# A change to a kernel

A Trainium2 kernel in raw Bass. Each change is traced through the code before it is run; then its result is given, and at the end why.

## The inputs

The reference program's inputs, by name, type and shape:

~~~text
x: float32 [1250, 512]
src: int32 [20000]
dst: int32 [20000]
edge_attr_4: float32 [20000, 4]
edge_attr_8: float32 [20000, 8]
L0_gnn_Wq: float32 [512, 512]
L0_gnn_Wk: float32 [512, 512]
L0_gnn_Wv: float32 [512, 512]
L0_gnn_Wo: float32 [512, 512]
L0_gnn_ln1_g: float32 [512]
L0_gnn_ln1_b: float32 [512]
L0_gnn_ln2_g: float32 [512]
L0_gnn_ln2_b: float32 [512]
L0_gnn_W1: float32 [512, 256]
L0_gnn_b1: float32 [256]
L0_gnn_W2: float32 [256, 512]
L0_gnn_b2: float32 [512]
L0_ffn_gate_w: float32 [8, 512]
L0_ffn_gate_b: float32 [8]
L0_ffn_w1: float32 [8, 512, 2048]
L0_ffn_b1: float32 [8, 2048]
L0_ffn_w2: float32 [8, 2048, 512]
L0_ffn_b2: float32 [8, 512]
L1_gnn_W_up0: float32 [128, 128]
L1_gnn_W_up1: float32 [128, 128]
L1_gnn_W_mlp1: float32 [8, 64]
L1_gnn_W_mlp2: float32 [64, 64]
L1_gnn_W_mlp3: float32 [64, 64]
L1_gnn_W_mlp4: float32 [64, 512]
L1_gnn_W_out0: float32 [256, 128]
L1_gnn_W_out1: float32 [256, 128]
L1_ffn_Wr_sp: float32 [512, 8]
L1_ffn_br_sp: float32 [8]
L1_ffn_Wr_fq: float32 [512, 8]
L1_ffn_br_fq: float32 [8]
L1_ffn_Ws1: float32 [512, 256]
L1_ffn_bs1: float32 [256]
L1_ffn_Ws2: float32 [256, 512]
L1_ffn_bs2: float32 [512]
L1_ffn_W1_sp: float32 [8, 512, 256]
L1_ffn_b1_sp: float32 [8, 256]
L1_ffn_W2_sp: float32 [8, 256, 512]
L1_ffn_b2_sp: float32 [8, 512]
L1_ffn_W1_fq: float32 [8, 512, 256]
L1_ffn_b1_fq: float32 [8, 256]
L1_ffn_W2_fq: float32 [8, 256, 512]
L1_ffn_b2_fq: float32 [8, 512]
~~~

## The kernel

This version passes the check below. Parts that the changes do not touch are left out, as marked.

~~~python
import math
from contextlib import ExitStack
import concourse.bass as bass
from concourse import mybir
F32 = mybir.dt.float32
F16 = mybir.dt.float16
F32R = mybir.dt.float32r
I32 = mybir.dt.int32
U32 = mybir.dt.uint32
ALU = mybir.AluOpType
ACT = mybir.ActivationFunctionType
X_AXIS = mybir.AxisListType.X
NODES, DIM, EDGES = 1250, 512, 20000
P = 125
TILES = NODES // P
KC = DIM // 128
HEADS, DK = 8, 64
LANES, EPP = 128, 2
HALFB, BLOCKS, REGIONS, REGION, CRING = 64, 2 * TILES, 4, 1024, 8
EMAIN = EDGES // LANES
ETAIL = EDGES - EMAIN * LANES
ECOLS = EMAIN + 1
FILLS = 4
BATCH = 16
GROUP = LANES * EPP
GROUPS = (EDGES + BLOCKS * (GROUP - 1)) // GROUP
GROUPS += GROUPS % 2
ETILES = GROUPS * EPP
SLOTS = ETILES * LANES
QUADS = -(-GROUPS // 4)
EHID = 64
ECHUNKS = -(-ETILES // 8)
REC = 16
EPS = 1e-5
CHUNKS = [(0, 512), (512, 512), (1024, NODES - 1024)]
# ... lines 36 to 41 stand in the diff
FF1 = 256
TT1 = (NODES + EXPERTS * (LANES - 1)) // LANES
TT1 += TT1 % 2
ROWS1 = TT1 * LANES
BANKS = ("sp", "fq")
SILU_2MOM = 1.679177
MUL = 128
class Chain:
    def __init__(self, engine, done):
        self.engine, self.done, self.n = engine, done, 0
    def __call__(self, instruction):
        instruction.then_inc(self.done, 1)
        self.n += 1
        self.engine.wait_ge(self.done, self.n)
def gnn_moe_gnn_moe(nc, I, out):
    top = ExitStack()
    used = {}
    def fresh(name):
        used[name] = used.get(name, 0) + 1
        return name if used[name] == 1 else f"{name}_{used[name]}"
    def tile_in(stack):
        return lambda name, shape, dt=F32: stack.enter_context(nc.sbuf_tensor(fresh(name), shape, dt))
    def bank_in(stack):
        return lambda name, shape, dt=F32: stack.enter_context(nc.psum_tensor(fresh(name), shape, dt))
    finished = []
    def sems_in(stack):
        def allocate(*names):
            handles = [nc.alloc_semaphore(name=fresh(n)) for n in names]
            stack.callback(finished.extend, handles)
            return handles
        return allocate
# ... lines 73 to 84 left out
    xin0 = dram("xin0", (EXPERTS * ROWS0 + 2 * NODES, DIM))
# ... lines 86 to 88 left out
    with top:
        sb = tile_in(top)
        X = sb("X", [P, TILES, DIM])
        FT = sb("FT", [128, KC, NODES])
        ident = sb("ident", [128, 128])
        ones = sb("ones", [128, 128])
        before = sb("before", [128, 128])
        earlier = sb("earlier", [128, 128])
        zeros = sb("zeros", [128, DIM])
# ... lines 98 to 102 left out
        def front(KT, V):
            with ExitStack() as st:
# ... lines 105 to 111 left out
                stats_done, root_done, applied, turned, turned_moved = sems_in(st)(
# ... lines 113 to 121 left out
                ge, oh, cum, again = (sb("ge", [LANES, BLOCKS + 1, ECOLS], F16), sb("oh", [LANES, BLOCKS, ECOLS], F16),
                                      sb("cum", [LANES, BLOCKS, ECOLS], F16), sb("again", [LANES, BLOCKS, ECOLS], F16))
                tmp = sb("tmp", [LANES, BLOCKS, ECOLS])
                rows, base, grp = sb("rows", [LANES, BLOCKS]), sb("base", [LANES, BLOCKS]), sb("grp", [LANES, BLOCKS])
# ... lines 126 to 133 left out
                W = [sb(f"Wqkv{i}", [128, KC, DIM]) for i in range(3)]
# ... lines 135 to 143 left out
                with nc.Block() as block:
# ... lines 145 to 171 left out
                    def _(pool):
# ... lines 173 to 185 left out
                        nc.gpsimd.affine_select(out=before[:], in_=before[:], compare_op=ALU.is_ge, fill=1.0,
                                                base=0, pattern=[[-1, 128]], channel_multiplier=1)
                        nc.gpsimd.affine_select(out=ident[:], in_=ident[:], compare_op=ALU.not_equal, fill=1.0,
                                                base=0, pattern=[[-1, 128]], channel_multiplier=1)
                        nc.gpsimd.affine_select(out=earlier[:], in_=earlier[:], compare_op=ALU.is_ge, fill=1.0,
                                                base=0, pattern=[[1, 128]], channel_multiplier=-1).then_inc(consts, 1)
# ... lines 192 to 347 left out
        def layer_norm(src, dst, gain=None, shift=None, add_to=None, turned_to=None, chunks=None, pool_work=None):
# ... lines 349 to 400 left out
        def turning(stack, src, dst, chunks, ready=None):
            chunks = chunks or [lambda t, k=k: src[:, t, 128 * k:128 * (k + 1)] for k in range(KC)]
            ps = bank_in(stack)("ps", [128, 4, 512])
            turned, moved = sems_in(stack)("turned", "moved")
# ... lines 405 to 547 left out
                S = sb("S", [P, 2, NODES])
# ... lines 549 to 626 left out
                        def step(r, par, h, earlier, after):
                            i = 2 * r + par
                            n = HEADS * i + h
                            if after >= 2:
                                pe.wait_ge(masked, n + 2)
                                ahead = (HEADS * par + h + 2) // HEADS
                                scores(ahead % 2, (h + 2) % HEADS, r + 1 + ahead // 2)
                            if earlier >= 2:
                                if h % 2 == 0:
                                    pe.wait_ge(copied, 2 * n)
                                if h == 2:
                                    pe.wait_ge(normed, i + 1)
                                values(par if h >= 2 else 1 - par, (h // 2 - 1) % PAIRS, h % 2)
                                if h == 1:
                                    spread_inverse(1 - par, i)
                            if after >= 1:
                                pe.wait_ge(copied, 2 * (n + 1))
                                pe.wait_ge(probs_ready, n + 2)
                                turn((h + 1) % HEADS)
# ... lines 646 to 688 left out
                        def step(r, par, h, earlier, after):
                            i = 2 * r + par
                            n = HEADS * i + h
                            if after >= 2:
                                dve.wait_ge(turned, 2 * (n + 1))
                                ahead = (HEADS * par + h + 2) // HEADS
                                mask(n + 2, ahead % 2, (h + 2) % HEADS, r + 1 + ahead // 2)
                            if h == 1 and earlier >= 2:
                                normalise(i - 1, 1 - par)
                            if after >= 1:
                                if earlier >= 3:
                                    dve.wait_ge(valued, pairs_before(r, par, h))
                                copy(n + 1, h + 1)
                            if h == 3 and i + 1 < TILES:
                                deepen(i + 1)
                            if h == HEADS - 1:
                                dve.wait_ge(probs_ready, n + 1)
                                nc.vector.reciprocal(rz[:], z[:, par, :]).then_inc(inverse, 1)
                                nc.vector.tensor_scalar(has[:], mx[:, par, h:h + 1], 1e20, None, ALU.is_lt).then_inc(inverse, 1)
                                dve.wait_ge(inverse, 3 * i + 2)
                                nc.vector.tensor_scalar(rz_wide[:], rz[:].unsqueeze(2).to_broadcast([P, HEADS, DK]),
                                                        has[:], None, ALU.mult).then_inc(inverse, 1)
# ... lines 711 to 733 left out
                        def step(r, par, h, earlier, after):
                            n = 2 * HEADS * r + HEADS * par + h
                            if h == 1 and earlier >= 2:
                                lift(2 * r + par - 1, 1 - par)
                            if after >= 2:
                                ahead = (HEADS * par + h + 2) // HEADS
                                exp(n + 2, ahead % 2, (h + 2) % HEADS)
                            if after >= 1:
                                if earlier >= 3:
                                    act.wait_ge(valued, pairs_before(r, par, h))
                                copy(n + 1, h + 1)
# ... lines 745 to 1016 left out
        def node_major_product(srcT, weights, k_chunks, dst, bias=None, add=None, pool_work=None):
            with ExitStack() as st:
                sb, pb = tile_in(st), bank_in(st)
                loaded, done, moved = sems_in(st)("w_loaded", "product_done", "product_moved")
                W = sb("Wnm", [128, k_chunks, DIM])
# ... lines 1022 to 1054 left out
        def feature_major_layer(srcT, weights, bias, dstT, m_chunks, function, sync_work=None, pool_work=None):
            with ExitStack() as st:
                sb, pb = tile_in(st), bank_in(st)
                loaded, turned, bias_ready, done, moved = sems_in(st)(
                    "w_loaded", "bias_turned", "bias_ready", "product_done", "product_moved")
                W = sb("Wfm", [128, KC, m_chunks * 128])
# ... lines 1061 to 1094 left out
        def gate(srcT, weights, weights_are_rows, bias, probs, best, bestI):
# ... lines 1096 to 1098 left out
            with ExitStack() as st:
                sb, pb = tile_in(st), bank_in(st)
                loaded, turned, w_ready, done, logits_in, exped, steps = sems_in(st)(
                    "w_loaded", "w_turned", "w_ready", "logits_done", "logits_in", "exped", "gate_steps")
                W = sb("Wg", [128, KC, per_tile])
# ... lines 1104 to 1108 left out
                with nc.Block() as block:
                    @block.sync
                    def _(sp):
                        for s in range(sets):
                            own = slice(EXPERTS * s, EXPERTS * (s + 1))
                            if weights_are_rows:
                                sp.dma_start(Wraw[:], weights[s]).then_inc(loaded, 16)
                            else:
                                sp.dma_start(W[:, :, own], weights[s].rearrange("(k p) n -> p k n", p=128)).then_inc(loaded, 16)
                            sp.dma_start(biasB[:, own], row(bias[s]).broadcast_to([P, EXPERTS])).then_inc(loaded, 16)
                    @block.tensor
                    def _(pe):
                        pe.wait_ge(loaded, 32 * sets)
                        if weights_are_rows:
# ... lines 1123 to 1125 left out
                            last.then_inc(turned, 1)
# ... lines 1127 to 1133 left out
                    def _(act):
                        if weights_are_rows:
                            act.wait_ge(turned, 1)
                            nc.scalar.activation(W[:], ps[:, 1, 0:KC * EXPERTS].rearrange("p (k e) -> p k e", k=KC),
                                                 ACT.Copy).then_inc(w_ready, 1)
# ... lines 1139 to 1141 left out
                    def _(dve):
                        step = Chain(dve, steps)
                        dve.wait_ge(loaded, 32 * sets)
                        dve.wait_ge(done, 1)
                        step(nc.vector.tensor_tensor(lg[:].rearrange("p (t s) e -> p t (s e)", s=sets),
                                                     ps[:P, 0, 0:TILES * per_tile].rearrange("p (t e) -> p t e", t=TILES),
                                                     biasB[:].unsqueeze(1).to_broadcast([P, TILES, per_tile]), ALU.add))
                        step(nc.vector.tensor_reduce(mx[:], lg[:], X_AXIS, ALU.max))
                        nc.vector.tensor_tensor(lg[:], lg[:], mx[:].unsqueeze(2).to_broadcast(wide),
                                                ALU.subtract).then_inc(logits_in, 1)
                        dve.wait_ge(exped, 1)
                        step(nc.vector.tensor_reduce(zs[:], probs[:], X_AXIS, ALU.add))
                        step(nc.vector.reciprocal(zs[:], zs[:]))
                        step(nc.vector.tensor_tensor(probs[:], probs[:], zs[:].unsqueeze(2).to_broadcast(wide), ALU.mult))
                        for n in range(n_rows):
                            best_of = nc.vector.max(best[:, n, :], probs[:, n, :])
                        step(best_of)
                        for n in range(n_rows):
                            index_of = nc.vector.max_index(bestI[:, n, :], best[:, n, :], probs[:, n, :])
                        step(index_of)
# ... lines 1162 to 1168 stand in the diff
                nc.gpsimd.memset(W2b[:], 0.0)
                nc.gpsimd.memset(W3b[:], 0.0).then_inc(blank, 1)
# ... lines 1171 to 1189 stand in the diff
                r, rest = divmod(step, 8)
                stage, x = divmod(rest, 2)
                batch = 2 * r + x
                cols = 64 * min(8, ETILES - 8 * batch)
                return r, stage, x, batch, cols
            def on_pe(pe, step):
                r, stage, x, batch, cols = where(step)
                if batch >= ECHUNKS:
                    return
                if step == 0:
                    pe.wait_ge(loaded, all_loaded)
# ... lines 1201 to 1212 stand in the diff
                r, stage, x, batch, cols = where(step)
                if batch >= ECHUNKS:
# ... lines 1215 to 1221 stand in the diff
                    dst = (h1[:, x, 0:cols], h2[:, x, 0:cols], h3[:, batch % 4, 0:cols])[stage - 1]
                    nc.scalar.activation(dst, banks[x][:, 0:cols], ACT.Silu, scale=scales[stage - 1]).then_inc(out[x], 1)
            def store(sp, batch):
                cols = 64 * min(8, ETILES - 8 * batch)
                sp.wait_ge(out[batch % 2], 4 * (batch // 2) + 4)
                sp.dma_start(h3_dram[:, 512 * batch:512 * batch + cols], h3[:, batch % 4, 0:cols]).then_inc(stored[batch % 4], 16)
            def all_stored(sp):
# ... lines 1229 to 1279 stand in the diff
                            step(nc.vector.tensor_tensor(oh[:, c], e8, idxF[:, :, c:c + 1].to_broadcast(wide), ALU.is_equal))
                        step(nc.vector.tensor_tensor(routed[:], oh[:, 0], oh[:, 1], ALU.add))
                        step(nc.vector.tensor_scalar(routed[:], routed[:], -1.0, None, ALU.add))
                        step(nc.vector.tensor_tensor(w8[:], oh[:, 0], best[:, :, 0:1].to_broadcast(wide), ALU.mult))
                        step(nc.vector.tensor_tensor(tmp[:], oh[:, 1], best[:, :, 1:2].to_broadcast(wide), ALU.mult))
# ... lines 1285 to 1327 stand in the diff
                            nc.tensor.transpose(ps[:EXPERTS, 0, 128 * t:128 * t + P], w8[:, t, :], ident[:P, :P])
                        for c in range(2):
                            if c == 1:
                                pe.wait_ge(first_out, 1)
# ... lines 1332 to 1370 stand in the diff
            for r in starts:
                m = min(128, target.shape[0] - r)
                sp.dma_start(target[r:r + m, :], zeros[:m, :]).then_inc(zeroed, 16)
            return 16 * len(starts)
        def row_scatter(stack, src, slots, choices, target):
            (sent,) = sems_in(stack)("rows_sent")
            def program(pool):
                for t in range(TILES):
                    for c in range(choices):
                        pool.indirect_dma_start(
                            out=target, out_offset=bass.IndirectOffsetOnAxis(ap=slots[:, t, c:c + 1], axis=0),
                            in_=src[:, t, :], in_offset=None).then_inc(sent, 16)
                pool.wait_ge(sent, 16 * TILES * choices)
            return program
# ... lines 1385 to 1395 stand in the diff
                x_loaded = sems_in(st)("x_loaded0", "x_loaded1")
# ... lines 1397 to 1409 stand in the diff
                flat = FT[:].rearrange("p k n -> p (k n)")
                xT, yT = (flat[:, KC * ROWS0 * i:KC * ROWS0 * (i + 1)].rearrange("p (k n) -> p k n", k=KC) for i in range(2))
                hid = sb("hid", [128, MC0, ROWS0])
                hid_ps, y_ps, turn_ps = pb("hid_ps", [128, 4, 512]), pb("y_ps", [128, 2, 512]), pb("turn_ps", [128, 2, 512])
                with nc.Block() as block:
                    def load_rows(sp, e, b):
                        rows = xin0[bass.ds(e * ROWS0, ROWS0), :].rearrange("(c p) d -> p c d", p=HALF0)
                        sp.dma_start(xe[b][:], rows).then_inc(x_loaded[b], 16)
                    def load_first(sp, e, b):
                        sp.dma_start(W1[b][:], I["L0_ffn_w1"][bass.ds(e, 1)].rearrange("a (k p) n -> p (a k) n", p=128)
                                     ).then_inc(w1_loaded[b], 16)
                    def load_second(sp, e, b):
                        sp.dma_start(W2[b][:], I["L0_ffn_w2"][bass.ds(e, 1)].rearrange("a (m p) n -> p (a m) n", p=128)
# ... lines 1423 to 1430 stand in the diff
                        load_second(sp, 1, 1)
                        with sp.Fori(0, EXPERTS // 2 - 1) as r:
                            for b in range(2):
                                sp.wait_ge(hid_done, MC0 * (2 * r + b + 1))
                                sp.sem_inc(tick, 1)
                                load_rows(sp, 2 * r + 2 + b, b)
                                load_first(sp, 2 * r + 2 + b, b)
                                sp.wait_ge(y_done, KC * (2 * r + b + 1))
                                sp.sem_inc(tick, 1)
                                load_second(sp, 2 * r + 2 + b, b)
                    @block.gpsimd
                    def _(pool):
                        with pool.Fori(0, EXPERTS // 2) as r:
                            for b in range(2):
                                pool.wait_ge(back_moved, 2 * (2 * r + b + 1) + 2)
                                pool.sem_inc(tick, 1)
                                rows = yout0[bass.ds((2 * r + b) * ROWS0, ROWS0), :].rearrange("(c p) d -> p c d", p=HALF0)
                                pool.dma_start(rows, ye[b][:]).then_inc(stored[b], 16)
                                pool.wait_ge(stored[b], 16 * (r + 1))
                                pool.sem_inc(y_free, 1)
                    @block.tensor
                    def _(pe):
                        pe.wait_ge(b_loaded, 32)
                        nc.tensor.transpose(y_ps[:, 0, 0:EXPERTS * MC0], b1raw[:], ident[:])
                        nc.tensor.transpose(y_ps[:, 1, 0:EXPERTS * KC], b2raw[:], ident[:EXPERTS * KC, :EXPERTS * KC]
                                            ).then_inc(b_turned, 1)
                        pe.wait_ge(b_ready, 2)
                        pe.sem_inc(back_moved, 2)
                        def turn(r, b):
                            e = 2 * r + b
                            pe.wait_ge(x_loaded[b], 16 * (r + 1))
                            for c in range(2):
# ... lines 1463 to 1467 left out
                                last.then_inc(x_turned, 1)
                        def back(e, x_tiles):
                            pe.wait_ge(y_moved, KC * (e + 1))
                            pe.wait_ge(x_moved, x_tiles)
                            for c in range(2):
# ... lines 1473 to 1475 left out
                                last.then_inc(back_done, 1)
                        def expert(r, b, is_first, is_last):
                            e = 2 * r + b
                            pe.wait_ge(w1_loaded[b], 16 * (r + 1))
                            pe.wait_ge(x_moved, 2 * (e + 1))
                            for m in range(MC0):
                                if m == 2 and not is_first:
                                    back(e - 1, 2 * (e + 1))
                                if m >= 4:
                                    pe.wait_ge(hid_moved, MC0 * e + m - 3)
# ... lines 1486 to 1488 left out
                                last.then_inc(hid_done, 1)
                            if not is_last:
                                turn(r + b, 1 - b)
                            pe.wait_ge(w2_loaded[b], 16 * (r + 1))
# ... lines 1493 to 1512 left out
                    def _(act):
# ... lines 1514 to 1517 left out
                        def rows_in(e):
# ... lines 1519 to 1548 left out
        def combine(picks, result=None):
            with ExitStack() as st:
                sb = tile_in(st)
                RING = 4
# ... lines 1553 to 1556 left out
                with nc.Block() as block:
# ... lines 1558 to 1565 left out
                    def _(pool):
                        for n, (t, source, slots, _) in enumerate(jobs):
                            if n >= RING:
                                pool.wait_ge(added, n - RING + 1)
                            pool.indirect_dma_start(
                                out=got[:, n % RING, :], out_offset=None, in_=source,
                                in_offset=bass.IndirectOffsetOnAxis(ap=slots(t), axis=0)).then_inc(arrived[n % RING], 16)
# ... lines 1573 to 1580 left out
        def mix_up(xT):
            with ExitStack() as st:
                sb, pb = tile_in(st), bank_in(st)
                loaded, done, moved, stored = sems_in(st)("w_loaded", "mixed", "mixed_moved", "mixed_stored")
                W = sb("Wup", [128, 2, MUL])
                rows = sb("rows", [P, TILES, DIM])
# ... lines 1587 to 1612 left out
        def messages(MSG):
            BATCH = 8
            FULL, REST = ETILES // BATCH, ETILES % BATCH
            OHY = 4
            with ExitStack() as st:
                sb, pb = tile_in(st), bank_in(st)
                RECS = sb("RECS", [128, ETILES, REC])
# ... lines 1620 to 1631 left out
                rows = sb("rows", [128, BATCH, DIM])
                lane = sb("lane", [128, HALFB])
                oh, ohy = sb("oh", [128, 2, BATCH, HALFB]), sb("ohy", [128, OHY, 4, HALFB])
# ... lines 1635 to 1845 left out
        def place_nodes(chosen, slots, expertI, sync_work=None):
            with ExitStack() as st:
                sb, pb = tile_in(st), bank_in(st)
                steps, oh_ready, totals = sems_in(st)("place_steps", "one_hots_ready", "totals_ready")
                wide = [P, TILES, EXPERTS]
                idxF = sb("idxF", [P, TILES])
                oh, before_me = sb("oh", wide), sb("before_me", wide)
                n, grp, gI, start = (sb("n", [P, EXPERTS]), sb("grp", [P, EXPERTS]), sb("gI", [P, EXPERTS], I32),
                                     sb("start", [P, EXPERTS]))
                slotF, ef = sb("slotF", [P, TILES]), sb("ef", [P, TT1])
# ... lines 1856 to 1904 left out
        def experts1(expertI, first):
            RING, STORES = 6, 3
            FC = FF1 // 128
            N = 2 * TT1
            with ExitStack() as st:
# ... lines 1910 to 1912 left out
                rows_in = sems_in(st)(*[f"rows_in{u}" for u in range(RING)])
                stored = sems_in(st)(*[f"rows_stored{u}" for u in range(STORES)])
                x_turned, x_moved, hid_done, hid_biased, hid_ready, hid_turned, hid_moved, y_done, y_moved = sems_in(st)(
# ... lines 1916 to 1926 left out
                with nc.Block() as block:
# ... lines 1928 to 1931 left out
                    def _(sp):
                        for n in range(N):
# ... lines 1934 to 1937 left out
                            rows = slice((n % TT1) * LANES, (n % TT1 + 1) * LANES)
# ... lines 1939 to 1946 left out
                    def _(pool):
                        for n in range(N):
                            rows = slice((n % TT1) * LANES, (n % TT1 + 1) * LANES)
# ... lines 1950 to 1954 left out
                    def _(pe):
# ... lines 1956 to 1963 left out
                        def up(n):
                            W, _, loaded = resident[n // TT1]
# ... lines 1966 to 1984 left out
                        def down(n):
                            W = resident[n // TT1][1]
# ... lines 1987 to 2006 left out
                    def _(act):
                        def x_back(n):
                            act.wait_ge(x_turned, n + 1)
                            if n >= 2:
                                act.wait_ge(hid_done, n - 1)
                            nc.scalar.activation(xT[:, n % 2, :, :], turn_ps[:, n % 2, :].rearrange("p (k n) -> p k n", k=KC),
                                                 ACT.Copy).then_inc(x_moved, 1)
                        x_back(0)
                        for s in range(N + 1):
                            if s + 1 < N:
                                x_back(s + 1)
                            if s >= 1:
                                act.wait_ge(hid_turned, s)
                                if s >= 3:
                                    act.wait_ge(y_done, s - 2)
                                nc.scalar.activation(hidT[:, (s - 1) % 2], back_ps[:, (s - 1) % 2, 0:FF1].rearrange(
                                    "p (m n) -> p m n", m=FC), ACT.Copy).then_inc(hid_moved, 1)
# ... lines 2024 to 2027 left out
                    def _(dve):
                        for s in range(N + 2):
                            if s < N:
                                dve.wait_ge(hid_done, s + 1)
# ... lines 2032 to 2035 left out
                            if s >= 2:
                                n = s - 2
                                dve.wait_ge(y_done, n + 1)
                                if n >= STORES:
                                    dve.wait_ge(stored[n % STORES], 16 * (n // STORES))
                                nc.vector.tensor_tensor(ye[n % STORES], y_ps[:, n % 2, :], b2B[n % RING][:], ALU.add
                                                        ).then_inc(y_moved, 1)
        whole_x = I["x"].rearrange("(t p) d -> p t d", p=P)
        with ExitStack() as attention:
            sb1 = tile_in(attention)
            KT, V = sb1("KT", [128, HEADS, NODES], F32R), sb1("V", [P, TILES, DIM])
            front(KT, V)
            LA = sb1("LA", [P, TILES, NODES])
            count_edges(LA)
            attend(KT, V, LA, FT)
        with ExitStack() as moe:
            sb1 = tile_in(moe)
            best, bestI = sb1("best", [P, TILES, 8]), sb1("bestI", [P, TILES, 8], U32)
            weight = sb1("weight", [P, TILES, 2])
            slot_in, slot_out = sb1("slot_in", [P, TILES, 2], I32), sb1("slot_out", [P, TILES, 2], I32)
            weights_of_first, load_first_weights = first_weights(moe)
            with ExitStack() as routing:
                sb2 = tile_in(routing)
# ... lines 2059 to 2066 stand in the diff
        with ExitStack() as graph:
            sb1 = tile_in(graph)
            with ExitStack() as up:
                sb2 = tile_in(up)
                N, NT = sb2("N", [P, TILES, DIM]), FT
                layer_norm(X, N, turned_to=NT, chunks=[lambda t: N[:, t, 0:MUL]] + [lambda t, m=m: N[:, t, MUL + m:DIM:3] for m in range(3)])
                mix_up(NT)
            MSG = sb1("MSG", [128, BLOCKS, DIM])
            messages(MSG)
            mix_out(MSG)
        with ExitStack() as ffn:
            sb1 = tile_in(ffn)
            best = sb1("best", [P, 2 * TILES, 8])
            first_bank, load_first_bank = bank_weights(ffn, BANKS[0])
            slots, experts = [], []
            for b in range(2):
                slots.append(sb1(f"slots{b}", [P, TILES, 1], I32))
                experts.append(sb1(f"expertI{b}", [P, TT1], I32))
            with ExitStack() as routing:
                sb2 = tile_in(routing)
                N, NT, hT = sb2("N", [P, TILES, DIM]), FT, sb2("hT", [128, 2, NODES])
                probs, bestI = sb2("probs", [P, 2 * TILES, EXPERTS]), sb2("bestI", [P, 2 * TILES, 8], U32)
                layer_norm(X, N, turned_to=NT)
# ... lines 2090 to 2120 left out
~~~

## The check

Each version is built for the chip and then run in the instruction-level simulator with its race detector on. The run must end, and the outputs must be finite and agree with the reference within bounds. A version can fail by a data race, a semaphore race, a deadlock, NaN or inf, wrong values, a read of memory that it has not written, or a refusal by the build. The simulator fills memory that was never written with NaN and refuses most reads of bytes that still belong to an earlier tile. The race detector takes semaphore waits and drains, with what follows from them, as order. Queue order serves between TensorE's matmuls and transposes, except in the row-tile case below; on another engine it does not order a compute instruction's write after an earlier compute instruction's read, whatever the distance. It also counts as data races, when nothing orders them, two engines on one PSUM bank and 32-partition quadrant, reads included; two matmuls from different row tiles of one tiling mode into one bank and quadrant; and two Pool instructions in which different Q7 cores both read or both write the same 16 partitions, the cores being counted from each operand's start partition. A wait on an engine's compute instruction covers its earlier compute instructions. Most reads of SBUF or PSUM bytes last written under another tensor's name are refused, padding included.

## Change 1, to the kernel above

~~~diff
--- before.py
+++ after.py
@@ -36,6 +36,7 @@
 EXPERTS = 8
 CAP0 = int(1.2 * NODES / EXPERTS)
 ROWS0 = CAP0 + 1
+SPLIT = 32
 HALF0 = ROWS0 // 2
 HID0 = 2048
 MC0 = HID0 // 128
@@ -1162,7 +1163,7 @@
         def edge_inputs(stack):
             sb = tile_in(stack)
             RECS = sb("RECS_mlp", [128, ETILES, REC])
-            W1b, W2b, W3b = sb("W1b", [2 * REC, 128]), sb("W2b", [128, 128]), sb("W3b", [128, 128])
+            W1b, W2b, W3b = sb("W1b", [128, 4, 128]), sb("W2b", [128, 128]), sb("W3b", [128, 128])
             blank, loaded = sems_in(stack)("mlp_blank", "mlp_loaded")
             def clear(pool):
                 nc.gpsimd.memset(W1b[:], 0.0)
@@ -1171,19 +1172,21 @@
             def load(sp):
                 sp.dma_start(RECS[:], rec_dram.rearrange("(p c) w -> p c w", p=128)).then_inc(loaded, 16)
                 sp.wait_ge(blank, 1)
+                for tile in range(8):
+                    half = tile % 2
+                    sp.dma_start(W1b[REC * tile + 8:REC * (tile + 1), tile // 2, EHID * half:EHID * (half + 1)], I["L1_gnn_W_mlp1"]).then_inc(loaded, 16)
                 for half in range(2):
                     mine = slice(EHID * half, EHID * (half + 1))
-                    sp.dma_start(W1b[REC * half + 8:REC * (half + 1), mine], I["L1_gnn_W_mlp1"]).then_inc(loaded, 16)
                     sp.dma_start(W2b[mine, mine], I["L1_gnn_W_mlp2"]).then_inc(loaded, 16)
                     sp.dma_start(W3b[mine, mine], I["L1_gnn_W_mlp3"]).then_inc(loaded, 16)
-            return (RECS, (W1b, W2b, W3b), loaded, 16 * 7), load, clear
+            return (RECS, (W1b, W2b, W3b), loaded, 16 * 13), load, clear
         def edge_layers(stack, inputs, banks):
             RECS, W, loaded, all_loaded = inputs
             sb = tile_in(stack)
             done = sems_in(stack)("layer_done0", "layer_done1")
             out = sems_in(stack)("layer_out0", "layer_out1")
             stored = sems_in(stack)(*[f"hidden_stored{b}" for b in range(4)])
-            fT, h1, h2 = sb("fTe", [2 * REC, 2, 512]), sb("h1e", [128, 2, 512]), sb("h2e", [128, 2, 512])
+            fT, h1, h2 = sb("fTe", [128, 2, 128]), sb("h1e", [128, 2, 512]), sb("h2e", [128, 2, 512])
             h3 = sb("h3e", [128, 4, 512])
             scales = (1 / math.sqrt(8), SILU_2MOM / math.sqrt(EHID), SILU_2MOM / math.sqrt(EHID))
             def where(step):
@@ -1201,12 +1204,16 @@
                 if 4 * r + stage > 0:
                     pe.wait_ge(out[x], 4 * r + stage)
                 if stage == 0:
+                    tiles = cols // 64
+                    last = nc.tensor.transpose(banks[x][0:REC * tiles, 0:128],
+                                               RECS[:, 8 * batch:8 * batch + tiles, :].rearrange("p t w -> p (t w)"), ident[:])
+                elif stage == 1:
                     for j in range(cols // 128):
-                        last = nc.tensor.transpose(banks[x][:2 * REC, 128 * j:128 * (j + 1)],
-                                                   RECS[:, 8 * batch + 2 * j:8 * batch + 2 * j + 2, :].rearrange("p t w -> p (t w)"),
-                                                   ident[:])
+                        used = REC * cols // 64
+                        last = nc.tensor.matmul(banks[x][:, 128 * j:128 * (j + 1)], W[0][0:used, j, :], fT[0:used, x, :],
+                                                start=True, stop=True)
                 else:
-                    src = (fT, h1, h2)[stage - 1]
+                    src = (h1, h2)[stage - 2]
                     last = nc.tensor.matmul(banks[x][:, 0:cols], W[stage - 1][:], src[:, x, 0:cols], start=True, stop=True)
                 last.then_inc(done[x], 1)
             def on_act(act, step):
@@ -1215,7 +1222,8 @@
                     return
                 act.wait_ge(done[x], 4 * r + stage + 1)
                 if stage == 0:
-                    nc.scalar.activation(fT[:, x, 0:cols], banks[x][:2 * REC, 0:cols], ACT.Copy).then_inc(out[x], 1)
+                    used = REC * cols // 64
+                    nc.scalar.activation(fT[0:used, x, :], banks[x][0:used, 0:128], ACT.Copy).then_inc(out[x], 1)
                 else:
                     if stage == 3 and batch >= 4:
                         act.wait_ge(stored[batch % 4], 16 * (batch // 4))
@@ -1229,51 +1237,70 @@
                 for b in range(4):
                     sp.wait_ge(stored[b], 16 * len(range(b, ECHUNKS, 4)))
             return on_pe, on_act, store, all_stored
-        def place_choices(best, bestI, weight, slot_in, slot_out, sync_work, pool_work, edges):
-            SPLIT = 32
+        def place_choices(N, best, bestI, weight, slot_in, slot_out, sync_work, edges):
             with ExitStack() as st:
                 sb, pb = tile_in(st), bank_in(st)
-                steps, numbered, w8_ready, turned, first_out, rows_in, compared, ranked = sems_in(st)(
-                    "place_steps", "nodes_numbered", "w8_ready", "turned", "first_out", "rows_in", "compared", "ranked")
-                zeroed, upper_in, lower_in = sems_in(st)("zeroed", "upper_in", "lower_in")
+                steps, numbered, w8_ready, turned, first_out, second_out, compared, ranked = sems_in(st)(
+                    "place_steps", "nodes_numbered", "w8_ready", "turned", "first_out", "second_out", "compared", "ranked")
+                upper_in, lower_in, unit_in, rows_in, owned, own_ready, bases_ready, slot_steps, sent = sems_in(st)(
+                    "upper_in", "lower_in", "unit_in", "rows_in", "owned", "own_ready", "bases_ready", "slot_steps", "rows_sent")
                 idxF = sb("idxF", [P, TILES, 2])
                 oh = sb("oh", [P, 2, TILES, EXPERTS])
                 w8, tmp, routed = (sb("w8", [P, TILES, EXPERTS]), sb("tmp", [P, TILES, EXPERTS]),
                                    sb("routed", [P, TILES, EXPERTS]))
                 w8T = sb("w8T", [SPLIT + EXPERTS, NODES], F32R)
                 ohT = sb("ohT", [SPLIT + EXPERTS, 2, NODES], F32R)
-                junk, same = sb("junk", [P, NODES]), sb("same", [P, P])
+                unit = sb("unit", [SPLIT + EXPERTS, EXPERTS], F32R)
+                (zeroed,) = sems_in(st)("zeroed")
+                junk, same = sb("junk", [P, 2, NODES]), sb("same", [P, 2, P])
                 own = sb("own", [P, TILES, 2])
                 parts = sb("parts", [P, TILES, 2, 3])
                 rank, keep = sb("rank", [P, TILES, 2]), sb("keep", [P, TILES, 2])
-                slotF, node, nodeF = (sb("slotF", [P, TILES, 2]), sb("node", [P, TILES, 2], I32),
-                                      sb("nodeF", [P, TILES, 2]))
+                base, node, nodeF = (sb("base", [P, TILES, 2]), sb("node", [P, TILES, 2], I32),
+                                     sb("nodeF", [P, TILES, 2]))
+                place, kept = sb("place", [P, TILES, 2]), sb("kept", [P, TILES, 2])
                 ps = pb("ps", [128, 2, 2048])
                 wide = [P, TILES, EXPERTS]
-                (slots_ready,) = sems_in(st)("slots_ready")
+                OWN = 1280
                 layer_pe, layer_act, store_hidden, all_stored = edge_layers(st, edges, [ps[:, x, 1536:2048] for x in range(2)])
                 LAYERS = 8 * -(-ECHUNKS // 2)
+                FIRST, SECOND = 8, 24
                 with nc.Block() as block:
                     @block.sync
                     def _(sp):
+                        sync_work(sp)
                         for b in range(ECHUNKS):
                             store_hidden(sp, b)
-                            if b == 7:
-                                sync_work(sp)
                         all_stored(sp)
                     @block.gpsimd
                     def _(pool):
+                        step = Chain(pool, slot_steps)
+                        column = zeros[:SPLIT + EXPERTS, 0:1]
+                        nc.gpsimd.tensor_copy(unit[:], column.to_broadcast([SPLIT + EXPERTS, EXPERTS]))
+                        nc.gpsimd.tensor_copy(w8T[:], column.to_broadcast([SPLIT + EXPERTS, NODES])).then_inc(zeroed, 1)
+                        nc.gpsimd.tensor_copy(ohT[:], column.unsqueeze(2).to_broadcast([SPLIT + EXPERTS, 2, NODES])).then_inc(zeroed, 1)
                         nc.gpsimd.iota(node[:], pattern=[[P, TILES], [NODES, 2]], base=EXPERTS * ROWS0,
                                        channel_multiplier=1).then_inc(numbered, 1)
-                        pool.wait_ge(slots_ready, 1)
-                        pool_work(pool)
+                        pool.wait_ge(bases_ready, 1)
+                        for t in range(TILES):
+                            pool.wait_ge(ranked, 2 * (t + 1))
+                            mine = place[:, t, :]
+                            step(nc.gpsimd.tensor_tensor(mine, parts[:, t, :, 0], parts[:, t, :, 1], ALU.add))
+                            step(nc.gpsimd.tensor_tensor(mine, mine, parts[:, t, :, 2], ALU.add))
+                            step(nc.gpsimd.tensor_scalar(kept[:, t, :], mine, CAP0 - 0.5, None, ALU.is_lt))
+                            step(nc.gpsimd.tensor_tensor(mine, mine, base[:, t, :], ALU.add))
+                            step(nc.gpsimd.tensor_tensor(mine, mine, kept[:, t, :], ALU.mult))
+                            step(nc.gpsimd.tensor_tensor(mine, mine, nodeF[:, t, :], ALU.add))
+                            step(nc.gpsimd.tensor_copy(slot_in[:, t, :], mine))
+                            for c in range(2):
+                                pool.indirect_dma_start(
+                                    out=xin0, out_offset=bass.IndirectOffsetOnAxis(ap=slot_in[:, t, c:c + 1], axis=0),
+                                    in_=N[:, t, :], in_offset=None).then_inc(sent, 16)
+                        pool.wait_ge(sent, 16 * 2 * TILES)
                     @block.vector
                     def _(dve):
                         step = Chain(dve, steps)
                         step(nc.vector.memset(parts[:], 0.0))
-                        nc.vector.tensor_copy(w8T[:], zeros[:SPLIT + EXPERTS, 0:1].to_broadcast([SPLIT + EXPERTS, NODES]))
-                        nc.vector.tensor_copy(ohT[:], zeros[:SPLIT + EXPERTS, 0:1].unsqueeze(2).to_broadcast([SPLIT + EXPERTS, 2, NODES])
-                                              ).then_inc(zeroed, 1)
                         step(nc.vector.tensor_copy(idxF[:], bestI[:, :, 0:2]))
                         e8 = count[:P, 0:EXPERTS].unsqueeze(1).to_broadcast(wide)
                         for c in range(2):
@@ -1285,43 +1312,52 @@
                         step(nc.vector.tensor_tensor(w8[:], w8[:], tmp[:], ALU.add))
                         step(nc.vector.tensor_tensor(w8[:], w8[:], routed[:], ALU.add))
                         dve.sem_inc(w8_ready, 1)
+                        dve.wait_ge(zeroed, 1)
+                        for first in (0, SPLIT):
+                            rows = slice(first, first + EXPERTS)
+                            nc.vector.tensor_copy(unit[rows, :], ident[rows, rows]).then_inc(unit_in, 1)
                         dve.wait_ge(numbered, 1)
                         step(nc.vector.tensor_copy(nodeF[:], node[:]))
+                        step(nc.vector.scalar_tensor_tensor(out=base[:], in0=idxF[:], scalar=float(ROWS0), in1=nodeF[:],
+                                                            op0=ALU.mult, op1=ALU.subtract))
+                        dve.sem_inc(bases_ready, 1)
                         dve.wait_ge(upper_in, 1)
                         nc.vector.tensor_tensor(w8T[SPLIT:SPLIT + EXPERTS, :].rearrange("e (t n) -> e t n", n=P),
                                                 ps[:EXPERTS, 0, 0:128 * TILES].rearrange("e (t n) -> e t n", n=128)[:, :, 0:P],
                                                 w8T[0:EXPERTS, :].bitcast(F32).rearrange("e (t n) -> e t n", n=P), ALU.subtract
                                                 ).then_inc(lower_in, 1)
+                        for c, copied in enumerate((first_out, second_out)):
+                            dve.wait_ge(copied, 1)
+                            nc.vector.tensor_copy(ohT[SPLIT:SPLIT + EXPERTS, c, :], ohT[0:EXPERTS, c, :]).then_inc(rows_in, 1)
+                        dve.wait_ge(owned, 1)
+                        own8 = ps[:P, 1, OWN:OWN + EXPERTS * TILES].rearrange("p (t e) -> p t e", e=EXPERTS)
+                        for c in range(2):
+                            step(nc.vector.tensor_tensor(tmp[:], own8, oh[:, c], ALU.mult))
+                            step(nc.vector.tensor_reduce(own[:, :, c], tmp[:], X_AXIS, ALU.add))
+                        dve.sem_inc(own_ready, 1)
                         for n in range(2 * TILES):
                             t, c = n // 2, n % 2
                             mine = own[:, t, c:c + 1]
-                            dve.wait_ge(ranked, n + 1)
+                            dve.wait_ge(compared, n + 1)
                             full = ps[:P, n % 2, 0:NODES]
-                            step(nc.vector.tensor_tensor(same[:], full[:, P * t:P * (t + 1)], ident[:P, :P], ALU.mult))
-                            step(nc.vector.tensor_reduce(mine, same[:], X_AXIS, ALU.add))
                             if t > 0:
-                                step(nc.vector.tensor_scalar(junk[:, 0:P * t], full[:, 0:P * t], mine, None, ALU.is_ge, ALU.add,
-                                                             accum_out=parts[:, t, c, 0:1]))
-                            step(nc.vector.tensor_scalar(junk[:, 0:NODES - P * t], full[:, P * t:NODES], mine, None,
-                                                         ALU.is_gt, ALU.add, accum_out=parts[:, t, c, 1:2]))
-                            step(nc.vector.scalar_tensor_tensor(out=same[:], in0=full[:, P * t:P * (t + 1)], scalar=mine,
-                                                                in1=earlier[:P, :P], op0=ALU.is_equal, op1=ALU.mult))
-                            dve.sem_inc(compared, 1)
-                            step(nc.vector.tensor_reduce(parts[:, t, c, 2:3], same[:], X_AXIS, ALU.add))
+                                nc.vector.tensor_scalar(junk[:, n % 2, 0:P * t], full[:, 0:P * t], mine, None, ALU.is_ge, ALU.add,
+                                                        accum_out=parts[:, t, c, 0:1])
+                            nc.vector.tensor_scalar(junk[:, n % 2, P * t:NODES], full[:, P * t:NODES], mine, None,
+                                                    ALU.is_gt, ALU.add, accum_out=parts[:, t, c, 1:2])
+                            nc.vector.scalar_tensor_tensor(out=same[:, n % 2, :], in0=full[:, P * t:P * (t + 1)], scalar=mine,
+                                                           in1=earlier[:P, :P], op0=ALU.is_equal, op1=ALU.mult,
+                                                           accum_out=parts[:, t, c, 2:3]).then_inc(ranked, 1)
+                        dve.wait_ge(ranked, 2 * TILES)
                         step(nc.vector.tensor_reduce(rank[:], parts[:], X_AXIS, ALU.add))
                         step(nc.vector.tensor_scalar(keep[:], rank[:], CAP0 - 0.5, None, ALU.is_lt))
-                        step(nc.vector.scalar_tensor_tensor(out=slotF[:], in0=idxF[:], scalar=float(ROWS0), in1=rank[:],
+                        step(nc.vector.scalar_tensor_tensor(out=rank[:], in0=idxF[:], scalar=float(ROWS0), in1=rank[:],
                                                             op0=ALU.mult, op1=ALU.add))
-                        step(nc.vector.tensor_tensor(slotF[:], slotF[:], keep[:], ALU.mult))
-                        step(nc.vector.tensor_copy(slot_out[:], slotF[:]))
+                        step(nc.vector.tensor_tensor(slot_out[:], rank[:], keep[:], ALU.mult))
                         step(nc.vector.tensor_tensor(weight[:], best[:, :, 0:2], keep[:], ALU.mult))
-                        step(nc.vector.tensor_scalar(keep[:], keep[:], -1.0, 1.0, ALU.mult, ALU.add))
-                        step(nc.vector.tensor_tensor(keep[:], keep[:], nodeF[:], ALU.mult))
-                        step(nc.vector.tensor_tensor(slot_in[:], slotF[:], keep[:], ALU.add))
-                        dve.sem_inc(slots_ready, 1)
                     @block.tensor
                     def _(pe):
-                        for step in range(0, 8):
+                        for step in range(0, FIRST):
                             layer_pe(pe, step)
                         pe.wait_ge(w8_ready, 1)
                         for t in range(TILES):
@@ -1332,39 +1368,45 @@
                             for t in range(TILES):
                                 last = nc.tensor.transpose(ps[:EXPERTS, 1, 128 * t:128 * t + P], oh[:, c, t, :], ident[:P, :P])
                             last.then_inc(turned, 1)
-                        for step in range(8, 16):
+                        for step in range(FIRST, SECOND):
                             layer_pe(pe, step)
-                        pe.wait_ge(rows_in, 1)
+                        pe.wait_ge(unit_in, 2)
                         pe.wait_ge(lower_in, 1)
+                        pe.wait_ge(second_out, 1)
+                        for t in range(TILES):
+                            last = nc.tensor.matmul(ps[:P, 1, OWN + EXPERTS * t:OWN + EXPERTS * (t + 1)], w8T[:, P * t:P * (t + 1)],
+                                                    unit[:], start=True, stop=True)
+                        last.then_inc(owned, 1)
+                        pe.wait_ge(rows_in, 2)
                         for n in range(2 * TILES):
                             t, c = n // 2, n % 2
+                            if n == 1:
+                                pe.wait_ge(own_ready, 1)
                             if n >= 2:
-                                pe.wait_ge(compared, n - 1)
+                                pe.wait_ge(ranked, n - 1)
                             for c0, cn in CHUNKS:
                                 last = nc.tensor.matmul(ps[:P, n % 2, c0:c0 + cn], ohT[:, c, P * t:P * (t + 1)],
                                                         w8T[:, c0:c0 + cn], start=True, stop=True)
-                            last.then_inc(ranked, 1)
-                            for step in range(16 + 3 * n, 16 + 3 * (n + 1)):
+                            last.then_inc(compared, 1)
+                            for step in range(SECOND + 3 * n, SECOND + 3 * (n + 1)):
                                 layer_pe(pe, step)
-                        for step in range(16 + 6 * TILES, LAYERS):
+                        for step in range(SECOND + 6 * TILES, LAYERS):
                             layer_pe(pe, step)
                     @block.scalar
                     def _(act):
-                        for step in range(0, 8):
+                        for step in range(0, FIRST):
                             layer_act(act, step)
                         act.wait_ge(turned, 1)
                         def row_of_tiles(bank):
                             return ps[:EXPERTS, bank, 0:128 * TILES].rearrange("e (t n) -> e t n", n=128)[:, :, 0:P]
                         def by_tile(rows):
                             return rows.rearrange("e (t n) -> e t n", n=P)
-                        act.wait_ge(zeroed, 1)
+                        act.wait_ge(zeroed, 2)
                         nc.scalar.activation(by_tile(w8T[0:EXPERTS, :]), row_of_tiles(0), ACT.Copy).then_inc(upper_in, 1)
-                        nc.scalar.activation(by_tile(ohT[0:EXPERTS, 0, :]), row_of_tiles(1), ACT.Copy)
-                        nc.scalar.activation(by_tile(ohT[SPLIT:SPLIT + EXPERTS, 0, :]), row_of_tiles(1), ACT.Copy).then_inc(first_out, 1)
+                        nc.scalar.activation(by_tile(ohT[0:EXPERTS, 0, :]), row_of_tiles(1), ACT.Copy).then_inc(first_out, 1)
                         act.wait_ge(turned, 2)
-                        nc.scalar.activation(by_tile(ohT[0:EXPERTS, 1, :]), row_of_tiles(1), ACT.Copy)
-                        nc.scalar.activation(by_tile(ohT[SPLIT:SPLIT + EXPERTS, 1, :]), row_of_tiles(1), ACT.Copy).then_inc(rows_in, 1)
-                        for step in range(8, LAYERS):
+                        nc.scalar.activation(by_tile(ohT[0:EXPERTS, 1, :]), row_of_tiles(1), ACT.Copy).then_inc(second_out, 1)
+                        for step in range(FIRST, LAYERS):
                             layer_act(act, step)
         def fill_zeros(sp, target, zeroed):
             starts = range(0, target.shape[0], 128)
@@ -1385,11 +1427,14 @@
         def first_weights(stack):
             sb = tile_in(stack)
             W1, W2 = sb("W1_0", [128, KC, HID0]), sb("W2_0", [128, MC0, DIM])
-            w1_loaded, w2_loaded = sems_in(stack)("w1_loaded0", "w2_loaded0")
+            w1_loaded, w2_loaded, b_loaded = sems_in(stack)("w1_loaded0", "w2_loaded0", "b_loaded")
+            b1raw, b2raw = sb("b1raw", [EXPERTS * MC0, 128]), sb("b2raw", [EXPERTS * KC, 128])
             def load(sp):
+                sp.dma_start(b1raw[:], I["L0_ffn_b1"].rearrange("e (m p) -> (e m) p", p=128)).then_inc(b_loaded, 16)
+                sp.dma_start(b2raw[:], I["L0_ffn_b2"].rearrange("e (m p) -> (e m) p", p=128)).then_inc(b_loaded, 16)
                 sp.dma_start(W1[:], I["L0_ffn_w1"][0].rearrange("(k p) n -> p k n", p=128)).then_inc(w1_loaded, 16)
                 sp.dma_start(W2[:], I["L0_ffn_w2"][0].rearrange("(m p) n -> p m n", p=128)).then_inc(w2_loaded, 16)
-            return (W1, W2, w1_loaded, w2_loaded), load
+            return (W1, W2, w1_loaded, w2_loaded, b1raw, b2raw, b_loaded), load
         def experts0(first):
             with ExitStack() as st:
                 sb, pb = tile_in(st), bank_in(st)
@@ -1397,13 +1442,13 @@
                 w1_loaded = [first[2], *sems_in(st)("w1_loaded1")]
                 w2_loaded = [first[3], *sems_in(st)("w2_loaded1")]
                 stored = sems_in(st)("stored0", "stored1")
-                (b_loaded, b_turned, b_ready, x_turned, x_moved, hid_done, hid_moved, y_done, y_moved, back_done,
+                (b_turned, b_ready, x_turned, x_moved, hid_done, hid_moved, y_done, y_moved, back_done,
                  back_moved, y_free, tick) = sems_in(st)(
-                    "b_loaded", "b_turned", "b_ready", "x_turned", "x_moved", "hid_done", "hid_moved", "y_done",
+                    "b_turned", "b_ready", "x_turned", "x_moved", "hid_done", "hid_moved", "y_done",
                     "y_moved", "back_done", "back_moved", "y_free", "tick")
                 W1 = [first[0], sb("W1_1", [128, KC, HID0])]
                 W2 = [first[1], sb("W2_1", [128, MC0, DIM])]
-                b1raw, b2raw = sb("b1raw", [EXPERTS * MC0, 128]), sb("b2raw", [EXPERTS * KC, 128])
+                b1raw, b2raw, b_loaded = first[4:]
                 b1T, b2T = sb("b1T", [128, EXPERTS * MC0]), sb("b2T", [128, EXPERTS * KC])
                 xe = [sb(f"xe{i}", [HALF0, 2, DIM]) for i in range(2)]
                 ye = [sb(f"ye{i}", [HALF0, 2, DIM]) for i in range(2)]
@@ -1423,8 +1468,6 @@
                                      ).then_inc(w2_loaded[b], 16)
                     @block.sync
                     def _(sp):
-                        sp.dma_start(b1raw[:], I["L0_ffn_b1"].rearrange("e (m p) -> (e m) p", p=128)).then_inc(b_loaded, 16)
-                        sp.dma_start(b2raw[:], I["L0_ffn_b2"].rearrange("e (m p) -> (e m) p", p=128)).then_inc(b_loaded, 16)
                         for b in range(2):
                             load_rows(sp, b, b)
                         load_first(sp, 1, 1)
@@ -2059,8 +2102,7 @@
                 N, probs = sb2("N", [P, TILES, DIM]), sb2("probs", [P, TILES, EXPERTS])
                 edges, load_edges, clear_edges = edge_inputs(routing)
                 dense(N, probs, best, bestI, load_edges, clear_edges)
-                to_experts = row_scatter(routing, N, slot_in, 2, xin0)
-                place_choices(best, bestI, weight, slot_in, slot_out, load_first_weights, to_experts, edges)
+                place_choices(N, best, bestI, weight, slot_in, slot_out, load_first_weights, edges)
             experts0(weights_of_first)
             combine([(yout0, lambda t, c=c: slot_out[:, t, c:c + 1], lambda t, c=c: weight[:, t, c:c + 1]) for c in range(2)])
         recycle()
~~~

### Trace

1. Hunks in order.
- `SPLIT = 32` becomes global.
- `W1b` becomes [128, 4, 128].
- `load` issues eight `W1b` DMAs; the `loaded` total becomes 16 * 13. `fT` becomes [128, 2, 128].
- `on_pe`: one transpose at stage 0, up to four matmuls at stage 1.
- `on_act`: stage 0 copies `used` partitions.
- `place_choices`: new tiles `unit`, `base`, `place`, `kept`; doubled `junk`, `same`; new semaphores; `OWN = 1280`; `sync_work` first; the zero fills, slot arithmetic and scatter move to Pool.
- DVE: writes `unit`, `base`, lower `ohT`, `own`; unchained ranking with a third `accum_out`; `compared` and `ranked` swap roles.
- PE and ACT: `FIRST, SECOND = 8, 24`, the own matmuls, `second_out`.
- `b1raw`, `b2raw`, `b_loaded` move to `first_weights` (three hunks); `row_scatter` leaves the call site.

2. Edge layer counts. GROUPS = 25100 // 256 = 98, ETILES = 196, ECHUNKS = 25, LAYERS = 104. DMAs on `loaded`: 1 + 8 + 4 = 13, matching `16 * 13`. Tile 0 writes `W1b[8:16, 0, 0:64]`, tile 3 `[56:64, 1, 64:128]`, tile 7 `[120:128, 3, 64:128]`, all after `sp.wait_ge(blank, 1)`, whose increment follows `memset(W1b[:])`.

3. Edge layer values. Batch 0: the transpose puts word w of tile k on partition 16k + w, columns 0:128. Matmul j is non-zero only on rows of tiles 2j and 2j+1, so block j gets tile 2j in features 0:64 and tile 2j+1 in 64:128, the old layout. Batch 24: tiles = 4, cols = 256, used = 64; ACT writes `fT[0:64, 0]` and matmuls j = 0, 1 read only `[0:used]`. All start at partition 0, one row tile. Is `fT` overwritten early? ACT's next stage 0 waits `done[x]` at 4(r+1)+1, a later PE instruction than the stage-1 matmuls. The zero weights meet only `RECS` words that the old matmuls also consumed.

4. Banks. `ps` has 2048 fp32 per side: side 0 is banks 0-3, side 1 banks 4-7; edge layers use 3 and 7. The own region, columns 1280:1360 of side 1, is bank 6, which the one-hot transposes also reach (t = 9 ends at 1277). Does PE write bank 6 while ACT reads it? `pe.wait_ge(second_out, 1)` precedes the own matmuls. DVE reads `own8` after `owned`. Trip n = 0 writes banks 0-2, freed by `lower_in`; n = 1 writes bank 6 through chunk (1024, 226) behind `pe.wait_ge(own_ready, 1)`, raised after four stepped instructions. Each own matmul is a single `start=True, stop=True` group, so cleared bits cost nothing.

5. Zero fills on Pool. `unit` carries no increment, but `w8T`'s fill follows with `zeroed` = 1, and a wait covers earlier instructions; DVE has `dve.wait_ge(zeroed, 1)` before writing `unit[0:8]` and `unit[32:40]`. ACT waits `zeroed` 2 before `w8T[0:8]` and `ohT[0:8]`. DVE's writes to `w8T[32:40]` and `ohT[32:40, c]` follow `upper_in`, `first_out`, `second_out`, all downstream of that wait. Every Pool operand starts at partition 0, so the same core serves the same partitions. PE waits `unit_in` 2 and `rows_in` 2, the full counts.

6. Value of `own`. `w8T[:, tile].T @ unit` adds row e and row 32+e, upper plus lower part, with zeros elsewhere. `full` at the diagonal adds the same two terms through the duplicated one-hot. Multiplying by `oh[:, c]` and reducing adds exact zeros, so `is_equal` sees equal numbers. `tmp` is reused only across `step` waits.

7. Unchained ranking. n = 0: DVE waits `compared` 1, skips `is_ge`, writes `junk[:, 0, 0:1250]`, `same[:, 0]`, `parts[:, 0, 0, 1:3]`. n = 1 uses slot 1. n = 2 (t = 1) rewrites slot 0 as `0:125` and `125:1250`, disjoint. Is that rewrite ordered after n = 0? DVE waits `compared` 3, which PE raises after `pe.wait_ge(ranked, 1)`, the last DVE instruction of n = 0. At n = 19, `compared` 20 follows `ranked` 18, the end of n = 17, same slot 1. The same wait frees the PSUM side. The three accumulators go to separate words of `parts`, zeroed by a stepped memset. `dve.wait_ge(ranked, 20)` precedes the final reduce. Which operation `accum_out` applies on `scalar_tensor_tensor` with `op1=ALU.mult`, the Trainium skill does not say; the code needs a sum.

8. Pool slots. `bases_ready` follows the stepped writes of `nodeF` and `base`. Tile t waits `ranked` 2(t+1): 2, 10 at t = 4, 20 at t = 9, covering both choices. Each instruction is a `step`, so in-place updates and the index read by the scatter are ordered. Kept: (rank + idx·188 − node) + node = idx·188 + rank; dropped: node. Largest node row is 1504 + 124 + 1125 + 1250 = 4003, inside 4004 rows; all values are exact in fp32 and rows are unique. `sent` reaches 20 · 16 = 320 as waited. DVE's closing block only reads `parts`, and `slot_out` = (idx·188 + rank)·keep is unchanged. The zero fill of `xin0` is in left-out lines.

9. Deadlock. PE runs steps 8-23 (batches 2-5) after raising `turned` 2; ACT reaches them after its three copies, which need `turned` and `zeroed` only. Batch 4 stage 3 waits `stored[0]` 16; SP issues four wait-free DMAs, then stores batch 0 after `out[0]` 4, reached in steps 0-7. DVE's `unit_in`, `lower_in`, `rows_in` precede its wait on `owned`; `own_ready` precedes the ranking. The interleaved steps run 24 to 83, the tail 84 to 103, so none is skipped or repeated. Pool's `iota` and fills precede its first wait.

10. Bias move. `b1raw`, `b2raw` and `b_loaded` live in the `moe` stack, are written under the same names that `experts0` reads, and `pe.wait_ge(b_loaded, 32)` takes both DMAs in full. The removed SP lines held no wait.

11. Legality. Pool touches only SBUF. Each DVE instruction has at most one PSUM tensor input, and the SBUF inputs of the two `scalar_tensor_tensor` calls start at partition 0, as the Trainium skill, "VectorE: DVE Perf Modes", requires. On F32R as a Pool output, F32R as a DVE copy input, and `is_lt` on Pool, the Trainium skill does not say. SBUF grows by about 4.5 KiB per partition; the total cannot be formed.

12. Weighing. No race, cycle, unwritten read or wrong index follows from the printed lines. What stays open is builder acceptance of the operands in step 11 and the accumulate operation in step 7. The riskiest new access is DVE's read of bank 6 against the n = 1 matmul, closed by `pe.wait_ge(own_ready, 1)`. The version should pass.

Verdict before the run: it passes the check (chance of passing: 68 in 100).

### Result

The version passed the check. It also gave the right result on a Trainium2 chip.

## Why change 1 passed

A near version failed with a data race:

~~~text
RaceCondition: Single-core race (core 0)
WRITE(junk) without proper synchronization with prior op WRITE(junk) which is DVE instruction #1026, but this WRITE is only synchronized with DVE instructions through #1025.
Prior Instruction I-6205 : DVE TensorScalarPtr wait:S[compared]>=1 out=[dt.float32@junk_set:[[1250, 125], [1, 1250]], dt.float32@parts_set+1:[[60, 125], [1, 1]]] in=[dt.float32@ps_3_set:[[4096, 125], [1, 1250]], dt.float32@own_set:[[20, 125], [1, 1]]] op0=AluOpType.is_gt reverse0=False op1=AluOpType.add reverse1=False apply_transpose=False is_tensor_scalar_addr=False is_scalar_tensor_tensor=False is_tensor_tensor_scan=False negate_second_output=False 
[cut]
~~~

From that version to this one:

~~~diff
--- before.py
+++ after.py
@@ -1253,5 +1253,5 @@
                 unit = sb("unit", [SPLIT + EXPERTS, EXPERTS], F32R)
                 (zeroed,) = sems_in(st)("zeroed")
-                junk, same = sb("junk", [P, NODES]), sb("same", [P, P])
+                junk, same = sb("junk", [P, 2, NODES]), sb("same", [P, 2, P])
                 own = sb("own", [P, TILES, 2])
                 parts = sb("parts", [P, TILES, 2, 3])
@@ -1342,9 +1342,9 @@
                             full = ps[:P, n % 2, 0:NODES]
                             if t > 0:
-                                nc.vector.tensor_scalar(junk[:, 0:P * t], full[:, 0:P * t], mine, None, ALU.is_ge, ALU.add,
+                                nc.vector.tensor_scalar(junk[:, n % 2, 0:P * t], full[:, 0:P * t], mine, None, ALU.is_ge, ALU.add,
                                                         accum_out=parts[:, t, c, 0:1])
-                            nc.vector.tensor_scalar(junk[:, P * t:NODES], full[:, P * t:NODES], mine, None,
+                            nc.vector.tensor_scalar(junk[:, n % 2, P * t:NODES], full[:, P * t:NODES], mine, None,
                                                     ALU.is_gt, ALU.add, accum_out=parts[:, t, c, 1:2])
-                            nc.vector.scalar_tensor_tensor(out=same[:], in0=full[:, P * t:P * (t + 1)], scalar=mine,
+                            nc.vector.scalar_tensor_tensor(out=same[:, n % 2, :], in0=full[:, P * t:P * (t + 1)], scalar=mine,
                                                            in1=earlier[:P, :P], op0=ALU.is_equal, op1=ALU.mult,
                                                            accum_out=parts[:, t, c, 2:3]).then_inc(ranked, 1)
~~~

The riskiest place is the DVE ranking loop, where the change drops the `step(...)` chain. Consecutive trips now have no wait on DVE's own earlier instructions, except what arrives through PE: trip n waits `dve.wait_ge(compared, n + 1)`, and PE raises that count after `pe.wait_ge(ranked, n - 1)`, which covers DVE only through trip n − 2. Trip n − 1 stays unordered.

The rule comes from the check and the message: on DVE, queue order is not taken as order between two writes of the same bytes; only semaphore waits and drains count.

The near version wrote `junk[:, P * t:NODES]` in one shared tile. Trips 0 and 1 both have t = 0 and cover columns 0:1250. The message names the prior write as the `is_gt` instruction with `wait:S[compared]>=1` (I-6205, DVE #1026), which is trip 0; the second write, synchronized only through #1025, is cut off, but it must be trip 1: trip 0 writes `junk` once, and every trip from n = 2 on is ordered behind trip 0.

This version indexes `junk[:, n % 2, ...]` and `same[:, n % 2, :]`, so neighbouring trips touch different slots and a slot is rewritten only two trips later, the distance the `ranked` and `compared` round trip orders. A single `same` would have the same gap (not reported in the message).

The trace in hindsight. Step 7 decided it: slot 0 at n = 2 behind `compared` 3 and `ranked` 1, slot 1 at n = 19 behind `ranked` 18. Steps 1 and 11 hold slips that do not touch the verdict. In step 1, the scatter does not move to Pool: it already ran there through `pool_work`. In step 11, `place_choices` has three `scalar_tensor_tensor` calls, not two (for `base`, `same` and `rank`), all with inputs from partition 0. The SBUF growth there is 5,180 bytes per partition, about 5.1 KiB, counting the moved `b1raw` and `b2raw`, not 4.5 KiB.

Step 12 ranked bank 6 as the riskiest access; the near version's run points at `junk` instead.

The result settles the doubts of step 11 (F32R as Pool output and DVE input, `is_lt` on Pool, SBUF space). Steps 2 and 9 were recounted and hold: 13 DMAs, 104 layer steps. Step 8 rested on the left-out zero fill of `xin0`; step 2 took for granted that the left-out `dense` runs both `load` and `clear`.

To carry over. When a change removes the per-instruction waits from an engine's loop, check how many trips back the remaining cross-engine waits reach, and that every scratch output, even a discarded one such as `junk`, has enough slots not to be rewritten sooner.
